# A change to a kernel

A Trainium2 kernel in raw Bass. Each change is traced through the code before it is run; then its result is given, and at the end why.

## The inputs

From the reference program:

~~~python
kernel_name = 'mk_seq_preln_d1_jaxref_r8_72a439'
_drawn_inputs = setup_inputs
def setup_inputs(seed: int=0):
    np.random.seed(seed)
    _w = jnp.asarray
    def _L0_attn_setup():
        import jax, jax.numpy as jnp
        import numpy as np
        B, N, D = (4, 512, 128)
        H, F = (16, 128)
        HD = D // H
        key = jax.random.key(seed)
        k1, k2, k3, k4, k5 = jax.random.split(key, 5)
        x = jax.random.normal(k1, (B, N, D), dtype=jnp.float32)
        W_qkv = jax.random.normal(k2, (3 * D, D), dtype=jnp.float32) * np.sqrt(2.0 / D)
        proj = jax.random.normal(k3, (H, HD, F), dtype=jnp.float32) / np.sqrt(HD)
        W_out = jax.random.normal(k4, (D, D), dtype=jnp.float32) * np.sqrt(2.0 / D)
        b_out = jnp.zeros((D,), dtype=jnp.float32)
        return {'x': x, 'W_qkv': W_qkv, 'proj': proj, 'W_out': W_out, 'b_out': b_out}
    _L0_attn_in = _L0_attn_setup()
    def _L0_ffn_setup():
        import jax, jax.numpy as jnp
        import numpy as np
        EMBED_DIM = 128
        HIDDEN_DIM = 512
        NUM_EXPERTS = 8
        TOP_K = 2
        key = jax.random.key(seed)
        ks = jax.random.split(key, 4)
        std1 = float(np.sqrt(2.0 / EMBED_DIM))
        std2 = float(np.sqrt(2.0 / HIDDEN_DIM))
        x = jax.random.normal(ks[0], (1, 256, EMBED_DIM), dtype=jnp.float32)
        w_router = jax.random.normal(ks[1], (EMBED_DIM, NUM_EXPERTS), dtype=jnp.float32) * 0.02
        w1 = jax.random.normal(ks[2], (NUM_EXPERTS, EMBED_DIM, HIDDEN_DIM), dtype=jnp.float32) * std1
        b1 = jnp.zeros((NUM_EXPERTS, HIDDEN_DIM), dtype=jnp.float32)
        w2 = jax.random.normal(ks[3], (NUM_EXPERTS, HIDDEN_DIM, EMBED_DIM), dtype=jnp.float32) * std2
        b2 = jnp.zeros((NUM_EXPERTS, EMBED_DIM), dtype=jnp.float32)
        return {'x': x, 'w_router': w_router, 'w1': w1, 'b1': b1, 'w2': w2, 'b2': b2}
    _L0_ffn_in = _L0_ffn_setup()
    _d = {'L0_attn_x': _L0_attn_in['x'], 'L0_attn_W_qkv': _L0_attn_in['W_qkv'], 'L0_attn_proj': _L0_attn_in['proj'], 'L0_attn_W_out': _L0_attn_in['W_out'], 'L0_attn_b_out': _L0_attn_in['b_out'], 'L0_ffn_w_router': _L0_ffn_in['w_router'], 'L0_ffn_w1': _L0_ffn_in['w1'], 'L0_ffn_b1': _L0_ffn_in['b1'], 'L0_ffn_w2': _L0_ffn_in['w2'], 'L0_ffn_b2': _L0_ffn_in['b2']}
    _x0 = _d['L0_attn_x']
    _d['L0_attn_x'] = jax.random.normal(jax.random.fold_in(jax.random.key(seed), 1), (8, 256, 128), dtype=_x0.dtype)
    del _x0
    return _d
def setup_inputs(seed=0):
    import zlib
    import numpy as np
    out = dict(_drawn_inputs(seed))
    spreads = {'L0_attn_b_out': (0.0, 0.1), 'L0_ffn_b1': (0.0, 0.377), 'L0_ffn_b2': (0.0, 0.378)}
    factors = {}
    for name, (base, spread) in spreads.items():
        noise = np.random.default_rng([zlib.crc32(name.encode()), seed]).standard_normal(out[name].shape)
        drawn = base * np.exp(spread * noise) if base else spread * noise
        out[name] = jnp.asarray(drawn.astype(out[name].dtype))
    for name, factor in factors.items():
        out[name] = (out[name] * factor).astype(out[name].dtype)
    return out
~~~

## The kernel

This version passes the check below. Parts that the changes do not touch are left out, as marked.

~~~python
import math
from contextlib import ExitStack
import concourse.bass as bass
from concourse import mybir
F32 = mybir.dt.float32
F32R = mybir.dt.float32r
U32 = mybir.dt.uint32
ALU = mybir.AluOpType
ACT = mybir.ActivationFunctionType
AX = mybir.AxisListType
P = 128
D = 128
B, N = 8, 256
T = B * N // P
TPB = N // P
H, HD, F = 16, 8, 128
G = 4
HG = H // G
KS = 97
U = 16
RING = 4
FR = 8
SLOT = 16
CH = 4
TC = T // CH
E, HID = 8, 512
C = HID // P
# ... lines 28 to 38 stand in the diff
        def ps(name, shape):
            return ctx.enter_context(nc.psum_tensor(name, shape, F32))
        def sem(name):
            return ctx.enter_context(nc.semaphore(name))
        ident_s = sb("ident_s", [P, P])
# ... lines 44 to 47 left out
        wr_s = sb("wr_s", [D, E])
        w_raw = sb("w_raw", [P, 2, 2, HID])
        w_hi = sb("w_hi", [P, 2, E, HID], F32R)
        w_lo = sb("w_lo", [P, 2, E, HID], F32R)
# ... lines 52 to 58 stand in the diff
        x_all = sb("x_all", [P, T, D])
        stats = sb("stats", [P, T, 6])
        mv = sb("mv", [P, T, 2])
        rstd = sb("rstd", [P, T])
        qk_hi = sb("qk_hi", [D, 2, T * P], F32R)
        qk_lo = sb("qk_lo", [D, 2, T * P], F32R)
        v_all = sb("v_all", [P, T, D])
        v_z = sb("v_z", [P, 2, TPB, H, 2 * SLOT])
        stack = sb("stack", [KS, 2, G, 2, N], F32R)
        exps = sb("exps", [P, RING, 512])
        feats = sb("feats", [P, FR, 512])
# ... lines 70 to 76 stand in the diff
        rden = sb("rden", [P, TPB * H])
        attn = sb("attn", [P, TPB, D])
        attnT = sb("attnT", [D, N])
        stats2 = sb("stats2", [P, TPB, 6])
        mv2 = sb("mv2", [P, TPB, 2])
        rstd2 = sb("rstd2", [P, TPB])
        x1_cur = sb("x1_cur", [P, 2, TPB, D])
        xn2 = sb("xn2", [P, TPB, D])
        xn2T = v_all[:].rearrange("p t d -> p (t d)")
        lmax = sb("lmax", [P, T])
        lexp = sb("lexp", [P, T, E])
        lsum = sb("lsum", [P, T])
        probs = sb("probs", [P, T, E])
        top8 = sb("top8", [P, T, 8])
# ... lines 91 to 103 stand in the diff
        x_lo = qk_lo[:, 1, :].rearrange("p (g n) -> p g n", n=GT)
        feat_ps = ps("feat_ps", [P, RING, 512])
        kv_ps = ps("kv_ps", [P, 512])
        at_ps = ps("at_ps", [P, 512])
        mix_ps = ps("mix_ps", [P, 512])
        x_ps = ps("x_ps", [P, 512])
        consts_in = sem("consts_in")
# ... lines 111 to 117 stand in the diff
        proj_split = sem("proj_split")
        ln_stats = sem("ln_stats")
        ln_mv = sem("ln_mv")
        ln_veps = sem("ln_veps")
# ... lines 122 to 154 left out
        xn2T_ps = sem("xn2T_ps")
        xn2T_sb = sem("xn2T_sb")
        logit_mm = sem("logit_mm")
        route = sem("route")
# ... lines 159 to 180 stand in the diff
        res_done = sem("res_done")
        stored = sem("stored")
        pe_met = sem("pe_met")
        dve_met = sem("dve_met")
        pool_met = sem("pool_met")
        sp_met = sem("sp_met")
        stack_in = [sem("stack_in_even"), sem("stack_in_odd")]
        stack_first = [sem(f"stack_first_{g}") for g in range(G)]
# ... lines 189 to 194 stand in the diff
            xt = x.rearrange("(t p) d -> p t d", p=P)
            sp.dma_start(x_all[:, 0:TC, :], xt[:, 0:TC, :]).then_inc(x_in[0], 16)
            sp.dma_start(ident_s[:], ident).then_inc(first_in, 16)
# ... lines 198 to 204 stand in the diff
            lo_v = qk_lo[:].bitcast(F32).rearrange("p s (b n) -> p s b n", n=N)
            st = stack[:].bitcast(F32)
            def stack_batch(b, k, hi_rows, lo_rows):
                for g in range(G):
                    there = stack_first[g] if is_first(b) else stack_in[k]
                    rows = slice(32 * g, 32 * g + 32)
                    for at, src in ((0, hi_rows), (32, lo_rows), (64, hi_rows)):
                        sp.dma_start(st[at:at + 32, k, g, :, :], src[rows]).then_inc(there, 16)
            sp.dma_start(woT_s[:], woT).then_inc(consts_in, 16)
            sp.dma_start(bout_s[:], bout).then_inc(consts_in, 16)
            sp.dma_start(wr_s[:], wr).then_inc(consts_in, 16)
            sp.dma_start(expert_no_s[:], expert_no).then_inc(consts_in, 16)
            sp.dma_start(b1_s[:], b1).then_inc(consts_in, 16)
            sp.dma_start(b2_s[:], b2).then_inc(consts_in, 16)
            sp.wait_ge(proj_split, 1)
# ... lines 220 to 222 left out
            sp.wait_ge(hi_done, 1)
            sp.wait_ge(lo_done, 1)
            for b in range(2):
                stack_batch(b, b, hi_v[:, :, b, :], lo_v[:, :, b, :])
            wcat_v = wcat.rearrange("(i k) p w n -> i k p w n", k=2)
            hi_k = qk_hi[:].bitcast(F32).rearrange("p s (i k n) -> p s i k n", n=N, k=2)
            lo_k = qk_lo[:].bitcast(F32).rearrange("p s (i k n) -> p s i k n", n=N, k=2)
            with sp.Fori(1, B // 2) as i:
                for k in range(2):
                    sp.wait_ge(feat_mm, i * (2 * U) + (k - 1) * U)
                    sp.sem_inc(sp_met)
                    sp.wait_ge(hi_done, i + 1)
                    sp.sem_inc(sp_met)
                    sp.wait_ge(lo_done, i + 1)
                    sp.sem_inc(sp_met)
                    stack_batch(i, k, hi_k[:, :, i, k, :], lo_k[:, :, i, k, :])
                    sp.wait_ge(wlo_done, i * 2 + (k - 1))
# ... lines 240 to 268 stand in the diff
            pool.memset(euler[:], math.e).then_inc(pool_set, 1)
            for c in range(CH):
                ts = slice(c * TC, (c + 1) * TC)
                pool.wait_ge(ln_mv, TC * (c + 1))
                pool.tensor_scalar(rstd[:, ts], mv[:, ts, 1], EPS, None, ALU.add).then_inc(ln_veps, 1)
                pool.wait_ge(ln_veps, c + 1)
                pool.wait_ge(pool_set, 1)
                pool.tensor_tensor(rstd[:, ts], rstd[:, ts], half_neg[:], ALU.pow).then_inc(ln_rstd, 1)
            pool.memset(v_z[:], 0.0).then_inc(pool_set, 1)
            pool.memset(kv_z[:], 0.0).then_inc(pool_set, 1)
            pool.wait_ge(pool_set, 3)
            ones_at = v_z[:].rearrange("p k j (s l h) c -> p l (k j s) h c", s=2, l=2)
            for l in range(2):
                pool.memset(ones_at[:, l, :, :, SLOT * l + HD], 1.0).then_inc(pool_set, 1)
            v_src = v_all[:].rearrange("p (b j) (s l h d) -> p b l (j s) h d", j=TPB, s=2, l=2, h=HG)
            def body(b, k, r, units, tail, norm):
                if units:
                    pool.wait_ge(v_done, r + 1)
                    pool.sem_inc(pool_met)
                    if not (isinstance(b, int) and b < 2):
                        pool.wait_ge(feat_used, b * U - (2 * U - 8))
                        pool.sem_inc(pool_met)
                    for l in range(2):
                        dst = v_z[:, k, :, :, :].rearrange("p j (s l h) c -> p l (j s) h c", s=2, l=2)
                        pool.tensor_copy(dst[:, l, :, :, SLOT * l:SLOT * l + HD], v_src[:, b, l]).then_inc(vz_done, 1)
                if norm:
                    pool.wait_ge(x1_done, b - 1)
                    pool.sem_inc(pool_met)
                    pool.wait_ge(l2_mv, b * 2 - 2)
                    pool.sem_inc(pool_met)
                    pool.tensor_scalar(rstd2[:], mv2[:, :, 1], EPS, None, ALU.add).then_inc(l2_veps, 1)
                    pool.wait_ge(l2_veps, b - 1)
                    pool.tensor_tensor(rstd2[:], rstd2[:], half_neg[:, 0:TPB], ALU.pow).then_inc(l2_rstd, 1)
                    pool.wait_ge(l2_rstd, b - 1)
                    pool.sem_inc(pool_met)
                    for j in range(TPB):
                        pool.tensor_scalar(xn2[:, j, :], x1_cur[:, k, j, :], mv2[:, j, 0:1], rstd2[:, j:j + 1],
                                           ALU.subtract, ALU.mult).then_inc(l2_xn, 1)
                    pool.tensor_copy(x1_v[:, b - 2, :], x1_cur[:, k].rearrange("p j d -> p (j d)")).then_inc(x1_kept, 1)
                if is_first(b):
                    pool.wait_ge(consts_in, 16 * CONSTS)
                    pool.wait_ge(ln_xn, T)
# ... lines 311 to 317 stand in the diff
                                       ALU.subtract).then_inc(wlo_done, 1)
            batches(pool, body)
            def x_lo_of(g):
                pool.wait_ge(xhi_done, g + 1)
                pool.tensor_tensor(x_lo[:, g, :], xn2T[:, g * GT:(g + 1) * GT], x_hi[:, g, :].bitcast(F32),
                                   ALU.subtract).then_inc(xlo_done, 1)
            x_lo_of(0)
            body(B, 0, B // 2, False, True, True)
            body(B + 1, 1, B // 2, False, False, True)
            x_lo_of(1)
            x_lo_of(2)
            def sum_experts(g):
                for e in range(1, E):
                    n = 7 * g + (e - 1)
                    if is_first(g) and e == 3:
                        t0 = logits_at[1][0]
# ... lines 334 to 337 left out
                    pool.wait_ge(gated_done, g * E + (e + 1))
# ... lines 339 to 345 left out
        def _(dve):
            def stats_of(c):
                for t in range(c * TC, (c + 1) * TC):
                    dve.bn_stats(stats[:, t, :], x_all[:, t, :]).then_inc(ln_stats, 1)
# ... lines 350 to 352 left out
            def norm_of(c):
# ... lines 354 to 356 left out
                for j in range(TC):
                    t = c * TC + j
                    dve.tensor_scalar(xn[:, c % 2, j, :], x_all[:, t, :], mv[:, t, 0:1], rstd[:, t:t + 1],
                                      ALU.subtract, ALU.mult).then_inc(ln_xn, 1)
            def lo_of(c):
                dve.wait_ge(hi_done, c + 1)
                cs = slice(c * TC * P, (c + 1) * TC * P)
                dve.tensor_tensor(qk_lo[:, :, cs], feat_ps[:, 2 * (c % 2):2 * (c % 2) + 2, :],
                                  qk_hi[:, :, cs].bitcast(F32), ALU.subtract).then_inc(lo_done, 1)
# ... lines 366 to 376 left out
            dve.tensor_tensor(proj_st[64:96, :], proj_raw[64:96, :], proj_st[64:96, :].bitcast(F32),
                              ALU.subtract).then_inc(proj_split, 1)
# ... lines 379 to 382 left out
            def l2_stats_of(b, k):
                dve.wait_ge(x1_done, b + 1)
                dve.sem_inc(dve_met)
                for j in range(TPB):
                    dve.bn_stats(stats2[:, j, :], x1_cur[:, k, j, :]).then_inc(l2_stats, 1)
            def l2_mv_of(b):
                dve.wait_ge(l2_stats, b * 2 + 2)
                dve.sem_inc(dve_met)
# ... lines 391 to 398 left out
            def attn_of(b):
                dve.wait_ge(rden_done, b + 1)
                dve.tensor_tensor(attn[:].rearrange("p j (h d) -> p (j h) d", d=HD), by_head[:, :, 0:HD],
                                  rden[:].rearrange("p (t o) -> p t o", o=1).to_broadcast((P, TPB * H, HD)),
                                  ALU.mult).then_inc(attn_done, 1)
# ... lines 404 to 407 left out
            def body(b, k, r, units, tail, norm):
                for u in range(U):
                    dve.wait_ge(exp_done, b * U + (u + 1))
                    if not (isinstance(b, int) and b * U + u < FR):
                        dve.wait_ge(feat_used, b * U + (u + 1 - FR))
                    dve.scalar_tensor_tensor(out=feats[:, u % FR, :], in0=exps[:, u % RING, :], scalar=1.0,
                                             in1=feat_ps[:, u % RING, :], op0=ALU.min, op1=ALU.max
                                             ).then_inc(feat_done, 1)
                    if norm and u == 0:
                        l2_stats_of(b - 2, k)
                    if norm and u == 1:
                        l2_mv_of(b - 2)
                    if tail and u == 6:
                        den_of(b - 1)
                    if tail and u == 7:
                        rden_of(b - 1)
                    if tail and u == 8:
                        attn_of(b - 1)
                    if tail and u == 14:
                        if isinstance(b, int):
                            dve.wait_ge(xb_done, 1)
                        x1_of(b - 1, 1 - k)
# ... lines 430 to 440 left out
            def shifted_of(r):
                t0, t1, bank = logits_at[r]
                lg = bank[:, 0:(t1 - t0) * E].rearrange("p (t e) -> p t e", e=E)
                dve.wait_ge(logit_mm, t1)
                link(dve.tensor_reduce(lmax[:, t0:t1], lg, AX.X, ALU.max))
                dve.tensor_tensor(lexp[:, t0:t1, :], lg, over_experts(lmax[:, t0:t1], t1 - t0),
                                  ALU.subtract).then_inc(shifted, 1)
            def probs_of(r):
                t0, t1, _ = logits_at[r]
                dve.wait_ge(lexp_done, r + 1)
                link(dve.tensor_reduce(lsum[:, t0:t1], lexp[:, t0:t1, :], AX.X, ALU.add))
                link(dve.reciprocal(lsum[:, t0:t1], lsum[:, t0:t1]))
                link(dve.tensor_tensor(probs[:, t0:t1, :], lexp[:, t0:t1, :],
                                       over_experts(lsum[:, t0:t1], t1 - t0), ALU.mult))
            def largest_of(t0, t1):
                for t in range(t0, t1):
                    ins = dve.max(top8[:, t, :], probs[:, t, :])
                link(ins)
                for t in range(t0, t1):
                    ins = dve.max_index(topi[:, t, :], top8[:, t, :], probs[:, t, :])
                link(ins)
                link(dve.tensor_copy(topf[:, t0:t1, :], topi[:, t0:t1, 0:2]))
            def gates_of(t0, t1):
                en = expert_no_s[:].rearrange("p (o e) -> p o e", o=1).to_broadcast((P, t1 - t0, E))
                for c in range(2):
                    link(dve.tensor_tensor(chosen[:, c, t0:t1, :], en,
# ... lines 467 to 476 stand in the diff
            gates_of(0, 4)
            den_of(B - 1)
            rden_of(B - 1)
            attn_of(B - 1)
            x1_g = x_all[:].rearrange("p (g t) d -> p g (t d)", t=GT // P)
            def body(g, units, tail):
                for u in range(UE):
                    e, c = u // C, u % C
                    if is_first(g) and u == 4:
                        x1_of(B - 1, 1)
                    if is_first(g) and u == 5:
                        l2_stats_of(B - 1, 1)
                    if is_first(g) and u == 6:
                        l2_mv_of(B - 1)
                    if is_first(g) and u == 10:
                        largest_of(4, 12)
                    if is_first(g) and u == 13:
                        gates_of(4, 12)
                    if is_first(g) and u == 16:
                        shifted_of(1)
                    if is_first(g) and u == 20:
                        probs_of(1)
                    if is_first(g) and u == 21:
# ... lines 500 to 510 stand in the diff
                            if not (isinstance(g, int) and g == 0 and u < 4):
                                dve.wait_ge(down_mm, g * UE + (u - 3))
                            dve.tensor_copy(gel_hi[:, c, :], gel[:, c, :]).then_inc(ghi_dve, 1)
                            dve.wait_ge(ghi_dve, g * (UE // 2) + (u // 2 + 1))
                        else:
                            dve.wait_ge(ghi_act, g * (UE // 2) + (u // 2 + 1))
                        dve.tensor_tensor(gel_lo[:, c, :], gel[:, c, :], gel_hi[:, c, :].bitcast(F32),
                                          ALU.subtract).then_inc(glo_done, 1)
                    if u % C == 3 and (units or u == 3) and not (u == 3 and not tail):
# ... lines 520 to 526 stand in the diff
                        elif not (isinstance(g, int) and g == 0 and ee < 3):
                            dve.wait_ge(acc_done, g * 7 + {1: 0, 2: -1, 7: -2}.get(ee, ee - 2))
                        dve.scalar_tensor_tensor(out=acc if ee == 0 else gated[:, ee % 2, :],
                                                 in0=(x_ps, mix_ps)[ee % 2][:], scalar=b2_s[:, ee:ee + 1],
                                                 in1=gate_w[:, ee % 2, :], op0=ALU.add, op1=ALU.mult
                                                 ).then_inc(gated_done, 1)
                    if tail and u == 9:
                        dve.wait_ge(back_ps, g)
                        if isinstance(g, int) and g == 1:
                            dve.wait_ge(x1_kept, B)
                        else:
                            dve.wait_ge(stored, g * 16 - 16)
                        dve.tensor_tensor(res[:].rearrange("p t d -> p (t d)"), kv_ps[:], x1_g[:, g - 1, :],
                                          ALU.add).then_inc(res_done, 1)
            groups(dve, body)
        @block.scalar
        def _(act):
            def xnT_of(c):
# ... lines 545 to 547 left out
                act.copy(xnT[:, c % 2, :], x_ps[:]).then_inc(xnT_sb, 1)
            def hi_of(c):
                act.wait_ge(qk_mm, c + 1)
                act.copy(qk_hi[:, :, c * TC * P:(c + 1) * TC * P],
                         feat_ps[:, 2 * (c % 2):2 * (c % 2) + 2, :]).then_inc(hi_done, 1)
            def v_of(c):
                act.wait_ge(v_mm, c + 1)
                act.copy(v_all[:, c * TC:(c + 1) * TC, :],
                         mix_ps[:].rearrange("p (t d) -> p t d", d=D)).then_inc(v_done, 1)
# ... lines 557 to 565 stand in the diff
                    xnT_of(c + 1)
                v_of(c)
            def atT_of(b):
                act.wait_ge(feat_used, b * U + U)
                act.copy(atT[:], at_ps[:]).then_inc(atT_sb, 1)
            def attnT_of(b):
                act.wait_ge(attnT_ps, b + 1)
                act.copy(attnT[:], at_ps[:, 0:N]).then_inc(attnT_sb, 1)
            def xn2T_of(b):
                act.wait_ge(xn2T_ps, b + 1)
                act.copy(xn2T_v[:, b, :], at_ps[:, N:2 * N]).then_inc(xn2T_sb, 1)
            def body(b, k, r, units, tail, norm):
                for u in range(U):
                    if units:
                        act.wait_ge(feat_mm, b * U + (u + 1))
                        act.activation(exps[:, u % RING, :], feat_ps[:, u % RING, :], ACT.Exp,
                                       bias=-1.0).then_inc(exp_done, 1)
                    if tail and u == 5:
                        atT_of(b - 1)
                    if norm and u == 10:
                        xn2T_of(b - 2)
                    if units and u in (7, 9):
                        w = (u - 7) // 2
                        act.wait_ge(w_in[k], r * 16 + 16)
                        act.copy(w_hi[:, w, b, :], w_raw[:, k, w, :]).then_inc(whi_done, 1)
                    if units and u == 11:
                        act.wait_ge(feat_used, b * U + 8)
                        act.copy(kvT[:], kv_ps[:, 0:2 * F]).then_inc(kvT_sb, 1)
                    if tail and u == 12:
                        attnT_of(b - 1)
                    if units and u == 13:
                        act.wait_ge(kvz_ps, b + 1)
                        src = kv_ps[:, 2 * F:4 * F].rearrange("p (s h l c) -> p l s h c", s=2, h=HG, l=2)
                        dst = kv_z[:].rearrange("p (s l h) c -> p l s h c", s=2, l=2)
                        for l in range(2):
                            cp = act.copy(dst[:, l, :, :, SLOT * l:SLOT * l + SLOT], src[:, l])
                        cp.then_inc(kvz_sb, 1)
            act.wait_ge(pool_set, 4)
            batches(act, body)
            def x_hi_of(g):
                act.wait_ge(xn2T_sb, 2 * g + 2)
                act.copy(x_hi[:, g, :], xn2T[:, g * GT:(g + 1) * GT]).then_inc(xhi_done, 1)
            x_hi_of(0)
            t1 = logits_at[0][1]
            act.wait_ge(shifted, 1)
            act.activation(lexp[:, 0:t1, :], lexp[:, 0:t1, :], ACT.Exp).then_inc(lexp_done, 1)
            act.wait_ge(pool_set, 1)
            act.activation(warm[:], half_neg[:, 0:1], ACT.Gelu_apprx_tanh)
            atT_of(B - 1)
            def body(g, units, tail):
                for u in range(UE if units else 0):
                    e, c = u // C, u % C
                    act.wait_ge(hid_mm, g * UE + (u + 1))
                    if not (isinstance(g, int) and g == 0 and u < 4):
                        act.wait_ge(glo_done, g * UE + (u - 3))
                    act.activation(gel[:, c, :], feat_ps[:, c, :], ACT.Gelu_apprx_tanh,
                                   bias=b1_s[:, e, c:c + 1]).then_inc(gelu_done, 1)
                    if is_first(g) and u == 1:
                        xn2T_of(B - 2)
                    if is_first(g) and u == 3:
                        attnT_of(B - 1)
                    if is_first(g) and u == 11:
                        xn2T_of(B - 1)
                    if is_first(g) and u in (6, 8, 14):
                        x_hi_of({6: 1, 8: 2, 14: 3}[u])
# ... lines 631 to 648 stand in the diff
            pe.wait_ge(first_in, 32)
            def xnT_of(c):
                pe.wait_ge(ln_xn, TC * (c + 1))
                if c:
                    pe.wait_ge(xnT_sb, c)
                for j in range(TC):
                    mm = pe.transpose(x_ps[:, j * P:(j + 1) * P], xn[:, c % 2, j, :], ident_s[:])
                mm.then_inc(xnT_ps, 1)
            def qk_of(c):
# ... lines 658 to 660 left out
                for s in range(2):
                    mm = pe.matmul(feat_ps[:, 2 * (c % 2) + s, :], wqkvT_s[:, s * D:(s + 1) * D], xnT[:, c % 2, :],
                                   start=True, stop=True)
                mm.then_inc(qk_mm, 1)
            def v_of(c):
                if c:
                    pe.wait_ge(v_done, c)
                for j in range(TC):
                    mm = pe.matmul(mix_ps[:, j * D:(j + 1) * D], xnT[:, c % 2, j * P:(j + 1) * P],
                                   wqkvT_s[:, 2 * D:3 * D], start=True, stop=True)
                mm.then_inc(v_mm, 1)
# ... lines 672 to 681 left out
            def feature(k, u):
                bank = u % RING
                if u < 8:
                    g, j = u // 2, u % 2
                    mm = pe.matmul(feat_ps[:, bank, :], stack[:, k, g, 1, j * P:(j + 1) * P],
                                   proj_st[:, g * 512:(g + 1) * 512], start=True, stop=True)
                else:
                    for h in (2 * (u - 8), 2 * (u - 8) + 1):
                        mm = pe.matmul(feat_ps[:, bank, (h % 2) * N:(h % 2 + 1) * N],
                                       proj_st[:, h * F:(h + 1) * F], stack[:, k, h // HG, 0, :],
                                       start=True, stop=True)
                mm.then_inc(feat_mm, 1)
            def kv_round(k, u):
                g, j = u // 2, u % 2
                for h in range(HG):
                    mm = pe.matmul(kv_ps[32 * h:32 * h + 32, (g // 2) * F:(g // 2 + 1) * F],
                                   v_z[:, k, j, HG * g + h, :], feats[:, u, h * F:(h + 1) * F],
                                   start=(g % 2 == 0 and j == 0), stop=(g % 2 == 1 and j == 1))
                mm.then_inc(feat_used, 1)
            def attn_round(g):
                for h in range(HG):
                    mm = pe.matmul(at_ps[32 * h:32 * h + 32, (g // 2) * N:(g // 2 + 1) * N],
                                   kv_z[:, HG * g + h, :], feats[:, 2 * g + h // 2, (h % 2) * N:(h % 2 + 1) * N],
                                   start=(g % 2 == 0), stop=(g % 2 == 1))
                mm.then_inc(feat_used, 2)
            def atok_of(b):
                pe.wait_ge(atT_sb, b + 1)
                for j in range(TPB):
                    for s in range(2):
                        mm = pe.transpose(mix_ps[:, (2 * j + s) * P:(2 * j + s + 1) * P],
                                          atT[:, s * N + j * P:s * N + (j + 1) * P], ident_s[:])
                mm.then_inc(atok_ps, 1)
            def attnT_of(b):
                pe.wait_ge(attn_done, b + 1)
                for j in range(TPB):
                    mm = pe.transpose(at_ps[:, j * P:(j + 1) * P], attn[:, j, :], ident_s[:])
                mm.then_inc(attnT_ps, 1)
            def y_of(b):
                pe.wait_ge(attnT_sb, b + 1)
                for j in range(TPB):
                    mm = pe.matmul(mix_ps[:, j * D:(j + 1) * D], attnT[:, j * P:(j + 1) * P], woT_s[:],
                                   start=True, stop=True)
                mm.then_inc(y_mm, 1)
            def xn2T_of(b):
                pe.wait_ge(l2_xn, b * 2 + 2)
                for j in range(TPB):
                    mm = pe.transpose(at_ps[:, N + j * P:N + (j + 1) * P], xn2[:, j, :], ident_s[:])
                mm.then_inc(xn2T_ps, 1)
            def body(b, k, r, units, tail, norm):
                if not is_first(b):
                    pe.wait_ge(stack_in[k], r * (12 * 16) + 12 * 16 * k)
                for u in range(U):
                    if is_first(b) and u == 2:
                        pe.wait_ge(lo_done, CH)
                    if is_first(b) and u < 8 and u % 2 == 0:
                        pe.wait_ge(stack_first[u // 2], 3 * 16)
                    if units:
                        if not (isinstance(b, int) and b * U + u < RING):
                            pe.wait_ge(feat_done, b * U + (u + 1 - RING))
                        feature(k, u)
                    if tail and u in (1, 2, 4):
                        attn_round((1, 2, 2, 3)[u - 1])
                    if units and u == 4:
                        pe.wait_ge(vz_done, b * 2 + 2)
                    if units and 4 <= u < 12:
                        kv_round(k, u - 4)
                    if tail and u == 7:
                        if norm:
                            pe.wait_ge(x1_done, b - 1)
                        atok_of(b - 1)
                    if norm and u == 9:
                        xn2T_of(b - 2)
                    if tail and u == 11:
                        if norm:
                            pe.wait_ge(xn2T_sb, b - 1)
                        attnT_of(b - 1)
                    if units and u == 12:
                        pe.wait_ge(kvT_sb, b + 1)
                        for s in range(2):
                            mm = pe.transpose(kv_ps[:, (2 + s) * F:(3 + s) * F], kvT[:, s * F:(s + 1) * F], ident_s[:])
                        mm.then_inc(kvz_ps, 1)
                    if tail and u == 14:
                        if isinstance(b, int):
                            pe.wait_ge(consts_in, 16 * CONSTS)
                        y_of(b - 1)
                    if units and u == 15:
                        pe.wait_ge(kvz_sb, b + 1)
                        attn_round(0)
            batches(pe, body)
            def logits_of(r):
                t0, t1, bank = logits_at[r]
                pe.wait_ge(xn2T_sb, t1 // TPB)
                for t in range(t0, t1):
                    mm = pe.matmul(bank[:, (t - t0) * E:(t - t0 + 1) * E], xn2T[:, t * P:(t + 1) * P], wr_s[:],
                                   start=True, stop=True)
                    mm.then_inc(logit_mm, 1)
            logits_of(0)
# ... lines 779 to 785 stand in the diff
                lhs = slice(c * P, (c + 1) * P)
                for i, (w, xs) in enumerate(((w_hi, x_hi), (w_hi, x_lo), (w_lo, x_hi))):
                    mm = pe.matmul(feat_ps[:, c, :], w[:, 0, e, lhs], xs[:, g, :], start=(i == 0), stop=(i == 2))
                mm.then_inc(hid_mm, 1)
            def down(g, u):
                e, c = (u // C) % E, u % C
# ... lines 792 to 797 left out
                if c == 0 and not (isinstance(g, int) and g == 0 and e < 2):
                    pe.wait_ge(gated_done, g * E + u // C - 1)
                if isinstance(n, int) and n == C:
                    pe.wait_ge(x1_done, B)
                lhs = slice(c * P, (c + 1) * P)
                for i, (w, xs) in enumerate(((w_hi, gel_hi), (w_hi, gel_lo), (w_lo, gel_hi))):
                    mm = pe.matmul((x_ps, mix_ps)[e % 2][:], w[:, 1, e, lhs], xs[:, c, :],
                                   start=(c == 0 and i == 0), stop=(c == C - 1 and i == 2))
                mm.then_inc(down_mm, 1)
            def body(g, units, tail):
# ... lines 808 to 810 left out
                for u in range(UE if units else 10):
# ... lines 812 to 815 left out
                    if (units and u >= LAG) or (tail and u < LAG):
                        down(g, u - LAG)
                    if is_first(g) and u == 0:
                        atok_of(B - 1)
                    if is_first(g) and u == 1:
                        xn2T_of(B - 2)
                    if is_first(g) and u == 3:
                        pe.wait_ge(xn2T_sb, B - 1)
                        attnT_of(B - 1)
                    if is_first(g) and u == 4:
                        y_of(B - 1)
                    if is_first(g) and u == 11:
                        xn2T_of(B - 1)
                    if is_first(g) and u == 15:
# ... lines 830 to 854 stand in the diff
                            pe.wait_ge(res_done, g - 1)
                        for t in range(GT // P):
                            mm = pe.transpose(kv_ps[:, t * P:(t + 1) * P], acc[:, t * P:(t + 1) * P], ident_s[:])
                        mm.then_inc(back_ps, 1)
            groups(pe, body)
_OUT = (B, N, D)
def kernel(L0_attn_x, L0_attn_W_qkv, L0_attn_proj, L0_attn_W_out, L0_attn_b_out, L0_ffn_w_router,
           L0_ffn_w1, L0_ffn_b1, L0_ffn_w2, L0_ffn_b2):
    import numpy as np
    import concourse.bacc as bacc
    from concourse.bass_utils import run_bass_kernel_spmd
    proj = np.asarray(L0_attn_proj)
# ... lines 867 to 875 stand in the diff
        "x": np.asarray(L0_attn_x).reshape(T * P, D),
        "wqkvT": np.asarray(L0_attn_W_qkv).T,
        "proj3": np.concatenate([proj3.reshape(96, H * F), np.ones((1, H * F), proj.dtype)]),
        "woT": np.asarray(L0_attn_W_out).T.reshape(2, 2, HG, HD, D).transpose(0, 2, 1, 3, 4).reshape(D, D),
        "bout": np.tile(np.asarray(L0_attn_b_out).reshape(1, D), (P, 1)),
        "wr": np.asarray(L0_ffn_w_router),
        "wcat": np.stack([w1, w2], axis=2),
        "b1": np.asarray(L0_ffn_b1).reshape(E, C, P).transpose(2, 0, 1),
# ... lines 884 to 895 stand in the diff
~~~

## The check

Each version is built for the chip and then run in the instruction-level simulator with its race detector on. The run must end, and the outputs must be finite and agree with the reference within bounds. A version can fail by a data race, a semaphore race, a deadlock, NaN or inf, wrong values, a read of memory that it has not written, or a refusal by the build. The simulator fills memory that was never written with NaN and refuses most reads of bytes that still belong to an earlier tile. The race detector takes semaphore waits and drains, with what follows from them, as order. Queue order serves between TensorE's matmuls and transposes, except in the row-tile case below; on another engine it does not order a compute instruction's write after an earlier compute instruction's read, whatever the distance. It also counts as data races, when nothing orders them, two engines on one PSUM bank and 32-partition quadrant, reads included; two matmuls from different row tiles of one tiling mode into one bank and quadrant; and two Pool instructions in which different Q7 cores both read or both write the same 16 partitions, the cores being counted from each operand's start partition. A wait on an engine's compute instruction covers its earlier compute instructions. Most reads of SBUF or PSUM bytes last written under another tensor's name are refused, padding included.

## Change 1, to the kernel above

~~~diff
--- before.py
+++ after.py
@@ -28,11 +28,10 @@
 GT = 512
 NG = T * P // GT
 EPS = 1e-5
-GR = 40
 LAG = 3
 UE = E * C
 CONSTS = 6
-def build(nc, x, wqkvT, proj3, woT, bout, wr, wcat, b1, b2, ident, expert_no, pick, out):
+def build(nc, x, wqkvT, proj3, woT, bout, wr, wcat, b1, b2, ident, expert_no, gates_dram, out):
     with ExitStack() as ctx:
         def sb(name, shape, dt=F32):
             return ctx.enter_context(nc.sbuf_tensor(name, shape, dt))
@@ -52,7 +51,6 @@
         b1_s = sb("b1_s", [P, E, C])
         b2_s = sb("b2_s", [D, E])
         expert_no_s = sb("expert_no_s", [P, E])
-        pick_st = sb("pick_st", [GR, E * P], F32R)
         half_neg = sb("half_neg", [P, TC])
         euler = sb("euler", [P, (GT // P) * E])
         warm = sb("warm", [P, 1])
@@ -70,7 +68,6 @@
         xn = feats[:, 0:2, :].rearrange("p k (j d) -> p k j d", d=D)
         proj_raw = feats[0:KS, 4:8, :].rearrange("p a n -> p (a n)")
         xnT = exps[:, 0:2, :]
-        pick_raw = exps[0:GR, 2:4, :].rearrange("p a n -> p (a n)")
         kvT = sb("kvT", [P, 2 * F])
         kv_z = sb("kv_z", [F, H, 2 * SLOT])
         atT = sb("atT", [P, 2 * N])
@@ -91,13 +88,13 @@
         topi = sb("topi", [P, T, 8], U32)
         topf = sb("topf", [P, T, 2])
         chosen = sb("chosen", [P, 2, T, E])
-        gate = sb("gate", [P, T, GR])
+        gate = sb("gate", [P, T, E])
+        gate_T = sb("gate_T", [E, 2, GT])
         res = sb("res", [P, GT // P, D])
         gel = feats[:, 0:4, :]
         acc = feats[:, 4, :]
         gated = feats[:, 6:8, :]
         gate_w = exps[:, 0:2, :]
-        gate_g = stack[0:GR, 0].rearrange("p g s n -> p (g s n)").rearrange("p (g n) -> p g n", n=GT)
         gel_hi = qk_hi[:, 0, :].rearrange("p (a n) -> p a n", n=GT)
         gel_lo = qk_lo[:, 0, :].rearrange("p (a n) -> p a n", n=GT)
         x_hi = qk_hi[:, 1, :].rearrange("p (g n) -> p g n", n=GT)
@@ -111,7 +108,7 @@
         first_in = sem("first_in")
         ones_in = sem("ones_in")
         projw_in = sem("projw_in")
-        pick_in = sem("pick_in")
+        gate_in = [sem("gate_in_even"), sem("gate_in_odd")]
         w_in = [sem("w_in_even"), sem("w_in_odd")]
         x_in = [sem("x_in_first"), sem("x_in_rest")]
         pool_set = sem("pool_set")
@@ -159,22 +156,19 @@
         lexp_done = sem("lexp_done")
         whi_done = sem("whi_done")
         wlo_done = sem("wlo_done")
-        pick_done = sem("pick_done")
         xhi_done = sem("xhi_done")
         xlo_done = sem("xlo_done")
         gates_done = sem("gates_done")
         shifted = sem("shifted")
         gateT_ps = sem("gateT_ps")
-        gateT_hi = sem("gateT_hi")
-        gateT_lo = sem("gateT_lo")
+        gateT_sb = sem("gateT_sb")
+        gate_out = sem("gate_out")
         hid_mm = sem("hid_mm")
         gelu_done = sem("gelu_done")
         ghi_act = sem("ghi_act")
         ghi_dve = sem("ghi_dve")
         glo_done = sem("glo_done")
         down_mm = sem("down_mm")
-        wb_mm = sem("wb_mm")
-        wb_sb = sem("wb_sb")
         gated_done = sem("gated_done")
         acc_done = sem("acc_done")
         back_ps = sem("back_ps")
@@ -189,6 +183,23 @@
         logits_at = ((0, T - GT // P, kv_ps), (T - GT // P, T, at_ps))
         def is_first(b):
             return isinstance(b, int) and b == 0
+        def batches(eng, body):
+            body(0, 0, 0, True, False, False)
+            body(1, 1, 0, True, True, False)
+            with eng.Fori(0, B // 2 - 1) as i:
+                body(i * 2 + 2, 0, i + 1, True, True, True)
+                body(i * 2 + 3, 1, i + 1, True, True, True)
+        GATES_AT = {0: 0, 18: 1, 22: 2, 26: 3}
+        def gate_bank(q):
+            return kv_ps if q == 0 else at_ps
+        def groups(eng, body):
+            body(0, True, False)
+            body(1, True, True)
+            with eng.Fori(2, NG) as g:
+                body(g, True, True)
+            body(NG, False, True)
+        x1_v = x_all[:].rearrange("p (b j) d -> p b (j d)", j=TPB)
+        xn2T_v = xn2T.rearrange("p (b n) -> p b n", n=N)
         block = ctx.enter_context(nc.Block())
         @block.sync
         def _(sp):
@@ -198,7 +209,6 @@
             sp.dma_start(wqkvT_s[:], wqkvT).then_inc(first_in, 16)
             sp.dma_start(x_all[:, TC:T, :], xt[:, TC:T, :]).then_inc(x_in[1], 16)
             sp.dma_start(proj_raw, proj3).then_inc(projw_in, 16)
-            sp.dma_start(pick_raw, pick).then_inc(pick_in, 16)
             for k in range(2):
                 sp.dma_start(w_raw[:, k, :, :], wcat[k]).then_inc(w_in[k], 16)
             hi_v = qk_hi[:].bitcast(F32).rearrange("p s (b n) -> p s b n", n=N)
@@ -240,29 +250,33 @@
                     sp.sem_inc(sp_met)
                     sp.dma_start(w_raw[:, k, :, :], wcat_v[i, k]).then_inc(w_in[k], 16)
             ot = out.rearrange("(g t p) d -> g p t d", p=P, t=GT // P)
-            for g in range(NG):
-                sp.wait_ge(res_done, g + 1)
-                sp.dma_start(ot[g], res[:]).then_inc(stored, 16)
-                sp.wait_ge(stored, 16 * (g + 1))
-        def batches(eng, body):
-            body(0, 0, 0, True, False, False)
-            body(1, 1, 0, True, True, False)
-            with eng.Fori(0, B // 2 - 1) as i:
-                body(i * 2 + 2, 0, i + 1, True, True, True)
-                body(i * 2 + 3, 1, i + 1, True, True, True)
-        GATES_AT = {0: 0, 18: 1, 22: 2, 26: 3}
-        def gate_bank(q):
-            return kv_ps if q == 0 else at_ps
-        def wide_bank(g):
-            return kv_ps if is_first(g) else at_ps
-        def groups(eng, body):
-            body(0, True, False)
-            body(1, True, True)
-            with eng.Fori(2, NG) as g:
-                body(g, True, True)
-            body(NG, False, True)
-        x1_v = x_all[:].rearrange("p (b j) d -> p b (j d)", j=TPB)
-        xn2T_v = xn2T.rearrange("p (b n) -> p b n", n=N)
+            gates_v = gates_dram.rearrange("e (g n) -> e g n", n=GT)
+            def gates_out(g):
+                sp.wait_ge(gateT_sb, g + 1)
+                if g:
+                    sp.wait_ge(gate_out, 16 * g)
+                sp.dma_start(gates_v[:, g, :], gate_T[:, g % 2, :]).then_inc(gate_out, 16)
+            def body(g, units, tail):
+                if is_first(g):
+                    gates_out(0)
+                if units:
+                    sp.wait_ge(gate_out, g * 16 + 16)
+                    sp.sem_inc(sp_met)
+                for e in range(E if units else 4):
+                    if units:
+                        if not (isinstance(g, int) and g == 0 and e < 2):
+                            sp.wait_ge(gated_done, g * E + (e - 1))
+                            sp.sem_inc(sp_met)
+                        sp.dma_start(gate_w[:, e % 2, :], gates_v[e:e + 1, g, :].to_broadcast((P, GT))
+                                     ).then_inc(gate_in[e % 2], 16)
+                    if is_first(g) and e >= 5:
+                        gates_out(e - 4)
+                    if tail and e == 3:
+                        sp.wait_ge(res_done, g)
+                        sp.sem_inc(sp_met)
+                        sp.dma_start(ot[g - 1], res[:]).then_inc(stored, 16)
+            groups(sp, body)
+            sp.wait_ge(stored, 16 * NG)
         @block.gpsimd
         def _(pool):
             pool.memset(half_neg[:], -0.5).then_inc(pool_set, 1)
@@ -311,7 +325,6 @@
                     pool.tensor_tensor(x_all[:], x_all[:],
                                        bout_s[:].rearrange("p (o d) -> p o d", o=1).to_broadcast((P, T, D)),
                                        ALU.add).then_inc(xb_done, 1)
-                    pool.memset(gate[:], 0.0).then_inc(pool_set, 1)
                 if units:
                     pool.wait_ge(whi_done, b * 2 + 2)
                     pool.tensor_tensor(w_lo[:, :, b, :], w_raw[:, k, :, :], w_hi[:, :, b, :].bitcast(F32),
@@ -467,10 +480,8 @@
                                            topf[:, t0:t1, c:c + 1].to_broadcast((P, t1 - t0, E)), ALU.is_equal))
                 link(dve.tensor_tensor(chosen[:, 0, t0:t1, :], chosen[:, 0, t0:t1, :], chosen[:, 1, t0:t1, :],
                                        ALU.add))
-                dve.wait_ge(pool_set, 7)
-                for a in (0, 32):
-                    dve.tensor_tensor(gate[:, t0:t1, a:a + E], probs[:, t0:t1, :], chosen[:, 0, t0:t1, :],
-                                      ALU.mult).then_inc(gates_done, 1)
+                dve.tensor_tensor(gate[:, t0:t1, :], probs[:, t0:t1, :], chosen[:, 0, t0:t1, :],
+                                  ALU.mult).then_inc(gates_done, 1)
             shifted_of(0)
             probs_of(0)
             largest_of(0, 4)
@@ -500,11 +511,6 @@
                         largest_of(12, 16)
                     if is_first(g) and u == 22:
                         gates_of(12, 16)
-                    if is_first(g) and u - 1 in GATES_AT:
-                        q = GATES_AT[u - 1]
-                        dve.wait_ge(gateT_hi, q + 1)
-                        dve.tensor_tensor(gate_g[32:GR, q, :], gate_bank(q)[32:GR, :],
-                                          gate_g[32:GR, q, :].bitcast(F32), ALU.subtract).then_inc(gateT_lo, 1)
                     if units:
                         if c % 2 == 1:
                             dve.wait_ge(gelu_done, g * UE + (u + 1))
@@ -520,7 +526,7 @@
                         q = (u - 7) // C
                         ee, n = q % E, g * E + q
                         dve.wait_ge(down_mm, g * UE + (C * q + C))
-                        dve.wait_ge(wb_sb, n + 1)
+                        dve.wait_ge(gate_in[ee % 2], g * (16 * E // 2) + 16 * (q // 2 + 1))
                         if ee == 0:
                             if tail:
                                 dve.wait_ge(back_ps, g)
@@ -557,9 +563,6 @@
             xnT_of(0)
             act.wait_ge(projw_in, 16)
             act.copy(proj_st[:], proj_raw).then_inc(proj_split, 1)
-            act.wait_ge(pick_in, 16)
-            act.copy(pick_st[:], pick_raw).then_inc(pick_done, 1)
-            act.wait_ge(pick_done, 1)
             for c in range(CH):
                 hi_of(c)
                 if c + 1 < CH:
@@ -631,18 +634,14 @@
                     if is_first(g) and u - 1 in GATES_AT:
                         q = GATES_AT[u - 1]
                         act.wait_ge(gateT_ps, q + 1)
-                        act.copy(gate_g[:, q, :], gate_bank(q)[0:GR, :]).then_inc(gateT_hi, 1)
+                        if q >= 2:
+                            act.wait_ge(gate_out, 16 * (q - 1))
+                        act.copy(gate_T[:, q % 2, :], gate_bank(q)[0:E, :]).then_inc(gateT_sb, 1)
                     if c % 2 == 1:
                         act.wait_ge(gelu_done, g * UE + u)
                         if not (isinstance(g, int) and g == 0 and u < 5):
                             act.wait_ge(down_mm, g * UE + (u - 4))
                         act.copy(gel_hi[:, c - 1, :], gel[:, c - 1, :]).then_inc(ghi_act, 1)
-                    if c == 3:
-                        n = g * E + e
-                        act.wait_ge(wb_mm, n + 1)
-                        if not (isinstance(g, int) and g == 0 and e < 2):
-                            act.wait_ge(gated_done, n - 1)
-                        act.copy(gate_w[:, e % 2, :], wide_bank(g)[:]).then_inc(wb_sb, 1)
             groups(act, body)
         @block.tensor
         def _(pe):
@@ -779,7 +778,6 @@
             pe.wait_ge(feat_done, B * U)
             for g in (1, 2, 3):
                 attn_round(g)
-            pe.wait_ge(pick_done, 1)
             pe.wait_ge(wlo_done, E)
             def up(g, u):
                 e, c = u // C, u % C
@@ -830,25 +828,14 @@
                         logits_of(1)
                     if is_first(g) and u in GATES_AT:
                         q = GATES_AT[u]
-                        pe.wait_ge(gates_done, (2, 4, 4, 6)[q])
+                        pe.wait_ge(gates_done, (1, 2, 2, 3)[q])
                         if q == 1:
                             pe.wait_ge(shifted, 2)
                         if q >= 2:
-                            pe.wait_ge(gateT_lo, q)
+                            pe.wait_ge(gateT_sb, q)
                         for t in range(GT // P):
-                            mm = pe.transpose(gate_bank(q)[0:GR, t * P:(t + 1) * P], gate[:, 4 * q + t, :], ident_s[:])
+                            mm = pe.transpose(gate_bank(q)[0:E, t * P:(t + 1) * P], gate[:, 4 * q + t, :], ident_s[:])
                         mm.then_inc(gateT_ps, 1)
-                    if units and u in (3, 5, 9, 13, 17, 21, 25, 29):
-                        e = u // C
-                        if is_first(g) and e == 0:
-                            pe.wait_ge(gateT_lo, 1)
-                        else:
-                            pe.wait_ge(wb_sb, g * E + e)
-                        if tail and e == 0:
-                            pe.wait_ge(gateT_lo, NG)
-                        pe.sem_inc(pe_met)
-                        pe.matmul(wide_bank(g)[:], pick_st[:, e * P:(e + 1) * P], gate_g[:, g, :], start=True,
-                                  stop=True).then_inc(wb_mm, 1)
                     if tail and u == 7:
                         pe.wait_ge(acc_done, g * 7)
                         if not (isinstance(g, int) and g == 1):
@@ -867,9 +854,6 @@
     proj3 = np.zeros((3, HG, HD, G, HG, F), proj.dtype)
     for j in range(HG):
         proj3[:, j, :, :, j, :] = proj.reshape(G, HG, HD, F)[:, j].transpose(1, 0, 2)
-    pick = np.zeros((GR, E, P), np.float32)
-    for e in range(E):
-        pick[e, e, :] = pick[32 + e, e, :] = 1.0
     w1 = np.asarray(L0_ffn_w1)
     w2 = np.asarray(L0_ffn_w2).reshape(E, C, P, D).transpose(0, 2, 1, 3).reshape(E, P, C * D)
     arrays = {
@@ -884,12 +868,12 @@
         "b2": np.asarray(L0_ffn_b2).T,
         "ident": np.eye(P, dtype=np.float32),
         "expert_no": np.tile(np.arange(E, dtype=np.float32), (P, 1)),
-        "pick": pick.reshape(GR, E * P),
     }
     arrays = {k: np.ascontiguousarray(v) for k, v in arrays.items()}
     nc = bacc.Bacc("TRN2", target_bir_lowering=False, num_devices=1)
     args = [nc.dram_tensor(k, v.shape, mybir.dt.from_np(v.dtype), kind="ExternalInput").ap() for k, v in arrays.items()]
     out = nc.dram_tensor("out", (T * P, D), F32, kind="ExternalOutput").ap()
-    build(nc, *args, out)
+    gates_dram = nc.dram_tensor("gates_dram", (E, T * P), F32, kind="Internal").ap()
+    build(nc, *args, gates_dram, out)
     r = run_bass_kernel_spmd(nc, [arrays], core_ids=[0])
     return r.results[0]["out"].reshape(B, N, D)
~~~

### Trace

1. Hunks in order.
   - `GR`, `pick`, `pick_st`, `pick_raw`, `gate_g` go, and `build` takes `gates_dram`.
   - `gate` shrinks to `[P, T, E]`; `gate_T` `[E, 2, GT]` is new.
   - Semaphores: `pick_in`, `pick_done`, `gateT_hi`, `gateT_lo`, `wb_mm`, `wb_sb` go; `gate_in[2]`, `gateT_sb`, `gate_out` come.
   - `batches`, `groups`, `GATES_AT`, `gate_bank`, `x1_v`, `xn2T_v` move above the block; `wide_bank` goes.
   - SP gets a `groups` body: gates to DRAM, broadcast rows into `gate_w`, output stores.
   - Pool loses the memset of `gate`; DVE loses `pool_set, 7` and makes one `gates_done` increment per call.
   - DVE drops the low split and waits `gate_in` instead of `wb_sb`.
   - ACT loses the pick copy and the `gate_w` copy; it copies `gate_bank(q)[0:E]` to `gate_T`.
   - PE loses the wide matmul and its waits; its `gates_done` counts are 1, 2, 2, 3.
   - The host drops `pick` and adds an internal DRAM tensor `(E, T * P)`.

2. Arguments and space. `arrays` now ends with `ident`, `expert_no`, followed by `gates_dram, out`, which is the new signature order. Per partition, `gate` falls from 2560 to 512 bytes, `pick_st` gives back 4096 and `gate_T` takes 4096. Space falls by 2048 bytes, and six semaphores are replaced by four.

3. Who fills `gate`? With E = 8 columns, `gates_of(0, 4)`, `(4, 12)`, `(12, 16)` write all of it before PE reads it. `gates_done` is 1, 2, 3 after them. PE reads tiles 0..3 at 1, 4..7 and 8..11 at 2, 12..15 at 3. The memset's wait has no remaining purpose here: the only printed wait for 7 on `pool_set` is removed with it, and ACT's 4 is still met by half_neg, euler, v_z, kv_z and the two ones memsets, six in all.

4. Transposes. The input `[128, 8]` gives `[8, 128]` fp32 in PSUM, four per bank; nothing accumulates, so clearing the bank's bits does no harm. For q = 0 the bank is `kv_ps`, whose logits DVE read before `gates_done` 1. For q = 1 it is `at_ps`, guarded by `shifted, 2`. For q = 2 and 3, `pe.wait_ge(gateT_sb, q)` covers ACT's read of trip q-1. Can `kv_ps` be overwritten by the back transposes in group 1 before ACT read q = 0? PE has already waited `gateT_sb` 3 at u = 26 of group 0, so that read is over. Later groups wait `res_done, g - 1` on DVE's read.

5. `gate_T` slots. ACT writes slot 0 for q = 0, slot 1 for q = 1, then slot 0 for q = 2 after `gate_out` 16, and slot 1 for q = 3 after 32. SP issues store g only after `sp.wait_ge(gate_out, 16 * g)`, so one store is in flight at a time and 16 can only mean store 0 landed, 32 store 1. The Trainium skill's DMA page warns that two DMAs sharing a semaphore can meet a wait early; here they never overlap.

6. DRAM. Store g writes columns of g; reads of group g follow `gate_out` of `g*16+16`: 16, 32, 48, 64. Stores 1 to 3 run beside group 0 reads but touch other columns. The same skill page says queue order does not order dependent DMAs; the wait on the full count does. Indices agree: element (e, g, t*128+p) holds tile 4g+t, row p, expert e, the order of the columns in `x_ps`.

7. First write of `gate_w`, a view of `exps[:, 0:2]`. Could DVE still be reading the old exponentials there? SP waits `gateT_sb` 1, which ACT raises after `gateT_ps`, which PE raises after `gates_done` 1, which DVE raises after its last feature read of `exps`. The tensor name is the same. ACT's own writes of `exps` also precede its `gateT_sb` copy. That chain closes it for e = 0 and e = 1, which carry no `gated_done` wait.

8. Slot reuse. At e = 2 of group 0 SP waits `gated_done` 1, expert 0 done. At e = 0 of group 2 it waits 15, which includes the previous group's expert 6; at e = 1, 16, its expert 7. Each reuse follows the DVE reader of that slot.

9. DVE's count. At u = 7, q = 0: `gate_in[0]` ≥ g*64+16. At u = 31, q = 6: g*64+64. At u = 3, q = -1, ee = 7, and `q // 2 + 1` is 0, so `gate_in[1]` ≥ g*64, the four odd rows of each earlier group. For g = 4 that is 256 = 16 rows × 16. The next DMA of a parity comes only after `gated_done` of the last, itself after this wait, so no count is mixed.

10. Does SP block itself in group 0? Row e = 5 is issued after `gated_done` 4 (DVE u = 19), then `gates_out(1)` waits `gateT_sb` 2 (ACT u = 19, fed by PE u = 18, `gates_done` 2 at DVE u = 13, `shifted` 2 at u = 16). Row 6 needs `gated_done` 5 (DVE u = 23), then store 2 needs ACT u = 23. ACT at u = 27 needs `gate_out` 32, store 1, which SP issued before row 6 and which needs nothing from u = 27. Row 7 needs `gated_done` 6 (DVE u = 27); expert 5 used row 5, already sent. No cycle.

11. Output. At e = 3 of group g ≥ 1 SP waits `res_done` g, raised at DVE u = 9; row 3 waited for expert 1 at u = 11, so this adds no stall. DVE's next write of `res` waits `stored` `g*16-16`: 16 at g = 2, 48 at g = 4. Group 4 runs e = 0..3 with only the store, and the final wait is 64. Stores are serial through `res`.

12. Removed waits. ACT's `pick_done` guarded the read of `exps[0:40, 2:4]`, gone with that read. PE's `wb_sb` guarded the wide bank, now unused after the gate transposes. PE's reuse of `x_ps`/`mix_ps` keeps its printed `gated_done` wait. The waits in PE's lines 812 to 815 are not printed and are unchanged.

13. Legality. ACT reads PSUM partitions 0..7 and writes SBUF; DMAs touch only SBUF and DRAM. A source may repeat, as the skill's DMA page allows, so the broadcast row is sound; `g` as a loop index in a DRAM view already occurs in `wcat_v[i, k]`. Values stay fp32 throughout, so the gates lose nothing against the split.

14. Weighing: no ordering, count or shape remains open. The riskiest new access is the first broadcast into `gate_w` over `exps`, closed by `sp.wait_ge(gateT_sb, g + 1)`. The forecast is a pass, with residual doubt over builder handling of the internal DRAM tensor.

Verdict before the run: it passes the check (chance of passing: 86 in 100).

### Result

The version passed the check.

## Why change 1 passed

A near version was refused by the build:

~~~text
ValueError: Cannot broadcast partition dimension for SBTensorHandle or PSumTensorHandle
  line 203, in build: @block.sync
  line 267, in _: groups(sp, body)
  line 195, in groups: body(0, True, False)
  line 261, in body: sp.dma_start(gate_w[:, e % 2, :], gate_T[e:e + 1, g, :].to_broadcast((P, GT))
~~~

From that version to this one:

~~~diff
--- before.py
+++ after.py
@@ -32,5 +32,5 @@
 UE = E * C
 CONSTS = 6
-def build(nc, x, wqkvT, proj3, woT, bout, wr, wcat, b1, b2, ident, expert_no, out):
+def build(nc, x, wqkvT, proj3, woT, bout, wr, wcat, b1, b2, ident, expert_no, gates_dram, out):
     with ExitStack() as ctx:
         def sb(name, shape, dt=F32):
@@ -90,4 +90,5 @@
         chosen = sb("chosen", [P, 2, T, E])
         gate = sb("gate", [P, T, E])
+        gate_T = sb("gate_T", [E, 2, GT])
         res = sb("res", [P, GT // P, D])
         gel = feats[:, 0:4, :]
@@ -95,5 +96,4 @@
         gated = feats[:, 6:8, :]
         gate_w = exps[:, 0:2, :]
-        gate_T = stack[0:E, 0].bitcast(F32).rearrange("p g s n -> p (g s n)").rearrange("p (g n) -> p g n", n=GT)
         gel_hi = qk_hi[:, 0, :].rearrange("p (a n) -> p a n", n=GT)
         gel_lo = qk_lo[:, 0, :].rearrange("p (a n) -> p a n", n=GT)
@@ -163,4 +163,5 @@
         gateT_ps = sem("gateT_ps")
         gateT_sb = sem("gateT_sb")
+        gate_out = sem("gate_out")
         hid_mm = sem("hid_mm")
         gelu_done = sem("gelu_done")
@@ -250,7 +251,15 @@
                     sp.dma_start(w_raw[:, k, :, :], wcat_v[i, k]).then_inc(w_in[k], 16)
             ot = out.rearrange("(g t p) d -> g p t d", p=P, t=GT // P)
+            gates_v = gates_dram.rearrange("e (g n) -> e g n", n=GT)
+            def gates_out(g):
+                sp.wait_ge(gateT_sb, g + 1)
+                if g:
+                    sp.wait_ge(gate_out, 16 * g)
+                sp.dma_start(gates_v[:, g, :], gate_T[:, g % 2, :]).then_inc(gate_out, 16)
             def body(g, units, tail):
+                if is_first(g):
+                    gates_out(0)
                 if units:
-                    sp.wait_ge(gateT_sb, g + 1)
+                    sp.wait_ge(gate_out, g * 16 + 16)
                     sp.sem_inc(sp_met)
                 for e in range(E if units else 4):
@@ -259,6 +268,8 @@
                             sp.wait_ge(gated_done, g * E + (e - 1))
                             sp.sem_inc(sp_met)
-                        sp.dma_start(gate_w[:, e % 2, :], gate_T[e:e + 1, g, :].to_broadcast((P, GT))
+                        sp.dma_start(gate_w[:, e % 2, :], gates_v[e:e + 1, g, :].to_broadcast((P, GT))
                                      ).then_inc(gate_in[e % 2], 16)
+                    if is_first(g) and e >= 5:
+                        gates_out(e - 4)
                     if tail and e == 3:
                         sp.wait_ge(res_done, g)
@@ -624,5 +635,7 @@
                         q = GATES_AT[u - 1]
                         act.wait_ge(gateT_ps, q + 1)
-                        act.copy(gate_T[:, q, :], gate_bank(q)[0:E, :]).then_inc(gateT_sb, 1)
+                        if q >= 2:
+                            act.wait_ge(gate_out, 16 * (q - 1))
+                        act.copy(gate_T[:, q % 2, :], gate_bank(q)[0:E, :]).then_inc(gateT_sb, 1)
                     if c % 2 == 1:
                         act.wait_ge(gelu_done, g * UE + u)
@@ -861,5 +874,6 @@
     args = [nc.dram_tensor(k, v.shape, mybir.dt.from_np(v.dtype), kind="ExternalInput").ap() for k, v in arrays.items()]
     out = nc.dram_tensor("out", (T * P, D), F32, kind="ExternalOutput").ap()
-    build(nc, *args, out)
+    gates_dram = nc.dram_tensor("gates_dram", (E, T * P), F32, kind="Internal").ap()
+    build(nc, *args, gates_dram, out)
     r = run_bass_kernel_spmd(nc, [arrays], core_ids=[0])
     return r.results[0]["out"].reshape(B, N, D)
~~~

The place most easily broken is how one gate row reaches all 128 partitions of `gate_w`. The near version read it straight from SBUF, `gate_T[e:e + 1, g, :].to_broadcast((P, GT))`, and the builder refused: "Cannot broadcast partition dimension for SBTensorHandle or PSumTensorHandle". The rule comes from that message. In the passing version the source is `gates_v[e:e + 1, g, :].to_broadcast((P, GT))`, a view of the DRAM tensor `gates_dram`, so the repeat is over DRAM addresses.

The DRAM detour creates a write-then-read between DMAs, which the Trainium skill's DMA page says the queue does not order. `sp.wait_ge(gate_out, g * 16 + 16)` orders each group's reads after its store. The count is unambiguous because `gates_out` waits `gate_out` at `16 * g` before the next store, so only one store is in flight. `gate_T` has two slots, and ACT's `act.wait_ge(gate_out, 16 * (q - 1))` holds q = 2 and q = 3 until stores 0 and 1 have landed. Each reuse of a `gate_w` slot waits on `gated_done`.

The trace in hindsight. Steps 6 and 13 carry the case: the DRAM source with its full-count wait, and the repeated source allowed there.

Step 8 is right for e = 0: "At e = 0 of group 2 it waits 15, which includes the previous group's expert 6". The wait is `g * E + (e - 1)` = 2 * 8 - 1 = 15; counting from group 0, the fifteenth increment is group 1's expert 6, so that reading holds, and e = 1 waits 16, expert 7. Step 12 is too broad in calling the wide bank "now unused after the gate transposes": `kv_ps`, the wide bank of group 0, still takes the back transposes, whose order step 4 gives. 

The pass settles the doubt of step 14 about the internal DRAM tensor for the build and simulator; a chip run is not run. Step 12 leaves PE's waits in left-out lines, unchanged by the diff.

To carry over. When a DMA copies one row to all partitions by broadcasting the partition dimension of its source, check that the source is a DRAM view and not an SBUF or PSUM tile, and, where a store fills that view, that a wait on the filling store's full semaphore count precedes the read.
